# A change to a kernel

A Trainium2 kernel in raw Bass. Each change is traced through the code before it is run; then its result is given, and at the end why.

## The inputs

From the reference program:

~~~python
kernel_name = 'mk_flamingo_gated_d2_seqx_r4_9b6004'
~~~

The reference program's inputs, by name, type and shape:

~~~text
x: float32 [8, 256, 512]
ctx_2048: float32 [8, 256, 512]
g_xattn: float32 [2]
g_ffn: float32 [2]
L0_xattn_q_w: float32 [512, 512]
L0_xattn_q_b: float32 [512]
L0_xattn_k_w: float32 [512, 512]
L0_xattn_k_b: float32 [512]
L0_xattn_v_w: float32 [512, 512]
L0_xattn_v_b: float32 [512]
L0_xattn_k_img_w: float32 [512, 512]
L0_xattn_k_img_b: float32 [512]
L0_xattn_v_img_w: float32 [512, 512]
L0_xattn_v_img_b: float32 [512]
L0_xattn_o_w: float32 [512, 512]
L0_xattn_o_b: float32 [512]
L0_xattn_norm_q_w: float32 [512]
L0_xattn_norm_k_w: float32 [512]
L0_xattn_norm_k_img_w: float32 [512]
L0_ffn_w_gate: float32 [2048, 512]
L0_ffn_w_up: float32 [2048, 512]
L0_ffn_w_down: float32 [512, 2048]
L0_ffn_ln_weight: float32 [2048]
L1_xattn_Wq: float32 [512, 2048]
L1_xattn_Wk: float32 [512, 2048]
L1_xattn_Wv: float32 [512, 2048]
L1_xattn_Wo: float32 [2048, 512]
L1_ffn_ln1_w: float32 [512]
L1_ffn_ln2_w: float32 [512]
L1_ffn_kv_d_w: float32 [512, 128]
L1_ffn_q_d_w: float32 [512, 128]
L1_ffn_k_u_w: float32 [128, 256]
L1_ffn_v_u_w: float32 [128, 512]
L1_ffn_q_u_w: float32 [128, 256]
L1_ffn_rope_k_w: float32 [512, 256]
L1_ffn_rope_q_w: float32 [128, 256]
L1_ffn_o_w: float32 [512, 512]
L1_ffn_sh_gate: float32 [512, 256]
L1_ffn_sh_up: float32 [512, 256]
L1_ffn_sh_down: float32 [256, 512]
L1_ffn_r_gate: float32 [7, 512, 256]
L1_ffn_r_up: float32 [7, 512, 256]
L1_ffn_r_down: float32 [7, 256, 512]
L1_ffn_router_w: float32 [512, 7]
L1_ffn_router_b: float32 [7]
~~~

## The kernel

This version passes the check below. Parts that the changes do not touch are left out, as marked.

~~~python
from contextlib import ExitStack
import numpy as np
import concourse.bass as bass
from concourse import mybir
ALU = mybir.AluOpType
ACT = mybir.ActivationFunctionType
AX = mybir.AxisListType
F32 = mybir.dt.float32
F32R = mybir.dt.float32r
BF16 = mybir.dt.bfloat16
I32 = mybir.dt.int32
U32 = mybir.dt.uint32
P = 128
BATCH, SEQ, D = 8, 256, 512
TOK = BATCH * SEQ
TILES = TOK // P
TB = SEQ // P
C = D // P
NH = 16
# ... lines 20 to 30 left out
def wait_apart(eng, sem, value, begun):
    eng.wait_ge(sem, value)
# ... lines 33 to 53 left out
class Norm:
    def __init__(self, nc, tag, x, begun, place, stats=None):
        self.x, self.begun, self.given = x, begun, stats is not None
        self.agg, self.var, self.rstd, self.tmp = (
            place(nc.sbuf_tensor(f"{tag}_ln_{n}", [P, TILES, *shape], F32))
# ... lines 59 to 78 left out
class Picks:
    def __init__(self, nc, ctx):
        def sb(name, shape, dt=F32):
            return ctx.enter_context(nc.sbuf_tensor(f"picks_{name}", shape, dt, side="right"))
        self.pick, self.share, self.spread = sb("pick", [P, C, P], F32R), sb("share", [P, 2, D // NH]), sb("spread", [P, 2, P])
PER_WEIGHT = 8
# ... lines 85 to 95 left out
class Attention:
    def __init__(self, nc, ctx, tag, begun, ident, units, scale, turned_buffers, causal=False):
# ... lines 98 to 100 left out
        def sb(name, shape, dt=F32):
            return ctx.enter_context(nc.sbuf_tensor(f"{tag}_{name}", shape, dt))
        self.prob = sb("prob", [P, 2, 4, SEQ])
        self.prob_t = sb("prob_t", [P, turned_buffers, TB, 4, SEQ])
        self.peak, self.neg_peak, self.mass, self.inv_mass = (sb(n, [P, 2, 4]) for n in ("peak", "neg_peak", "mass", "inv_mass"))
        self.s_ps = ctx.enter_context(nc.psum_tensor(f"{tag}_s_ps", [P, 4, SEQ], F32))
# ... lines 107 to 110 left out
        self.s_ready, self.peak_found, self.peak_done, self.exp_done = sem("s_ready"), sem("peak_found"), sem("peak_done"), sem("exp_done")
# ... lines 112 to 118 left out
    def scores(self, pe, b, u, q_of, k_of, mask=None, ident_b=None):
        n, w = b * self.units + u, self.keys(u)
        for j in range(4):
            if j % 2 == 0:
                pe.wait_ge(self.exp_done, 2 * n - 1 + j // 2 if u > 0 else 2 * n)
            if mask is not None:
                pe.matmul(self.s_ps[:, j, w - P:w], ident_b, mask, start=True, stop=False, skip_group_check=True)
            mm = pe.matmul(self.s_ps[:, j, 0:w], q_of(u, j), k_of(u, j)[:, 0:w], start=mask is None, stop=True,
                           skip_group_check=mask is not None)
            if j % 2 == 1:
                mm.then_inc(self.s_ready, 1)
    def find_peak(self, dve, b, u, scale=None):
        n, w = b * self.units + u, self.keys(u)
        for half in range(2):
            js = slice(2 * half, 2 * half + 2)
            peak, neg_peak = self.peak[:, u % 2, js], self.neg_peak[:, u % 2, js]
            dve.wait_ge(self.s_ready, 2 * n + (half + 1))
            dve.tensor_reduce(peak, self.s_ps[:, js, 0:w], AX.X, ALU.max).then_inc(self.peak_found, 1)
            dve.wait_ge(self.peak_found, 2 * n + (half + 1))
            if scale is None:
                ins = dve.tensor_scalar(neg_peak, peak, -self.scale, None, ALU.mult)
            else:
                ins = dve.tensor_scalar(neg_peak, peak, scale, -1.0, ALU.mult, ALU.mult)
            ins.then_inc(self.peak_done, 1)
    def exponentials(self, act, b, u, scale=None):
        n, w = b * self.units + u, self.keys(u)
        act.wait_ge(self.t_ready, at(b, TB * self.units, TB * (u - 1)))
        for j in range(4):
            if j % 2 == 0:
                act.wait_ge(self.peak_done, 2 * n + (j // 2 + 1))
# ... lines 149 to 205 left out
def image_attention(nc, x_res, ident, begun, x_dram, ctx_t, w_t, rows, gate, handed, picks):
    tag = "a"
    HD = D // NH
# ... lines 209 to 213 left out
    PIECE = 1024
    PIECES = 3 * PER_WEIGHT
    PLACES_OF_STEPS = {-1: (0, 2, 1, 1, 2), 0: (2, 4, 2, 4, 6), 1: (1, 2, 1, 3, 4), 2: (1, 2, 1, 2, 3), 3: (0, 1, 0, 1, 2)}
    STEPS = {i: sum(n) for i, n in PLACES_OF_STEPS.items()}
    FIRST_STEP = {i: sum(n for j, n in STEPS.items() if j < i) for i in STEPS}
    with ExitStack() as ctx:
        def sb(name, shape, dt=F32):
            return ctx.enter_context(nc.sbuf_tensor(f"{tag}_{name}", shape, dt))
# ... lines 222 to 244 left out
        neg_peak = sb("neg_peak", [P, TB, P])
# ... lines 246 to 254 left out
        s_ps = ctx.enter_context(nc.psum_tensor(f"{tag}_s_ps", [P, 4, TB, SEQ], F32))
# ... lines 256 to 270 left out
        s_ready, peak_done, st_ready, exp_done = sem("s_ready"), sem("peak_done"), sem("st_ready"), sem("exp_done")
# ... lines 272 to 276 left out
        def here(s):
            return 0 <= s < BATCH
        TURNS = range(-2, BATCH)
        PLACES = (("mt", 0), ("xt0", 1), ("v0", 1), ("xt1", 1), ("v1", 1), ("q0", 1), ("m0", 0), ("q1", 1), ("kt0", 1),
# ... lines 281 to 300 left out
        def steps_of(i, place):
            if i not in STEPS:
                return range(0)
            first = FIRST_STEP[i] + sum(PLACES_OF_STEPS[i][:place])
# ... lines 305 to 314 left out
        def _(sp):
# ... lines 316 to 332 left out
            def load_piece(k):
# ... lines 334 to 339 left out
                cols = slice(n % PER_WEIGHT * PIECE, (n % PER_WEIGHT + 1) * PIECE)
                sp.dma_start(piece(k), handed.w_dram[n // PER_WEIGHT][:, cols]).then_inc(piece_in[r], 16)
            def store_piece(k):
                n = k - PIECES
                cols = slice(n % PER_WEIGHT * PIECE, (n % PER_WEIGHT + 1) * PIECE)
                sp.wait_ge(rounded, n + 1)
                sp.dma_start(handed.wq_dram[n // PER_WEIGHT][:, cols], piece(k).bitcast(BF16)[:, 0:PIECE]).then_inc(piece_out[buffer_of[k]], 16)
# ... lines 347 to 351 left out
            for i in STEPS:
                first = FIRST_STEP[i]
# ... lines 354 to 371 left out
            await_ready(sp, "q1", BATCH - 1)
# ... lines 373 to 376 left out
        def _(pool):
            def context_low(s):
                pool.wait_ge(ctx_hi_done, s + 1)
                if s > 0:
                    await_ready(pool, "v1", s - 1)
# ... lines 382 to 403 left out
            pool.memset(neg_peak[:, :, :], 0.0).then_inc(blanked, 1)
# ... lines 405 to 408 left out
            for j in range(4):
                if j > 0:
                    pool.wait_ge(picked, C * j)
                for c in range(C):
                    pool.affine_select(out=pick_f[:, c, :], in_=pick_f[:, c, :], compare_op=ALU.not_equal, fill=1.0,
                                       base=-(HD * j + c), pattern=[[0, P]], channel_multiplier=1).then_inc(picked, 1)
# ... lines 415 to 440 left out
        def _(pe):
# ... lines 442 to 463 left out
            def values(s, t):
                use(f"v{t}", s, projected(ctx_hi, ctx_lo, WV, t))
            def queries(s, t):
                if t == 0:
                    await_free(pe, "xt0", s)
                    await_free(pe, "xt1", s)
# ... lines 470 to 479 left out
            def turn_peaks(i):
                def emit(bank):
                    for t in range(TB):
                        mm = pe.transpose(bank[:, t * P:(t + 1) * P], neg_peak[:, t, :], ident[:, :])
                    return mm
                pe.wait_ge(peak_done, C * i + C)
                use("mt", i, emit)
            def scores(s, c):
                if c == 0:
                    if s > 0:
                        pe.wait_ge(exp_done, 2 * C * s)
                    for name in ("kt0", "kt1", "qt0", "qt1"):
                        await_free(pe, name, s)
                else:
                    pe.wait_ge(peak_done, C * s + c)
                for t in range(TB):
                    tok = slice(t * P, (t + 1) * P)
                    for n, (q, k) in enumerate(((qt_hi, kt_lo), (qt_hi, kt_hi), (qt_lo, kt_hi))):
                        for j in range(4):
                            mine = slice(HD * j, HD * (j + 1))
                            mm = pe.matmul(s_ps[:, j, t, :], q[mine, c, tok], k[mine, c, :], start=n == 0, stop=n == 2)
                mm.then_inc(s_ready, 1)
            def turned_scores(i, c):
                if c == 0:
                    pe.wait_ge(pick_done, 1)
                    await_free(pe, "mt", i)
                else:
                    pe.wait_ge(exp_done, 2 * (C * i + c))
                for t in range(TB):
                    tok = slice(t * P, (t + 1) * P)
                    for n, (k, q) in enumerate(((kt_lo, qt_hi), (kt_hi, qt_hi), (kt_hi, qt_lo))):
                        for j in range(4):
                            mine = slice(HD * j, HD * (j + 1))
                            pe.matmul(s_ps[:, j, t, :], k[mine, c, tok], q[mine, c, :], start=n == 0, stop=False)
                    for j in range(4):
                        mine = slice(HD * j, HD * (j + 1))
                        mm = pe.matmul(s_ps[:, j, t, :], pick[mine, c, :], peak_t[mine, :], start=False, stop=True)
                mm.then_inc(st_ready, 1)
            def weigh(i, c):
                n = C * i + c
                if c == 0:
                    await_free(pe, "v0", i)
                    await_free(pe, "v1", i)
# ... lines 523 to 525 left out
                for t in range(TB):
                    for j in range(4):
                        head = slice((4 * c + j) * HD, (4 * c + j + 1) * HD)
                        mm = pe.matmul(o_ps[HD * j:HD * (j + 1), c % 2, :], v[:, i % 2, t, head], prob[:, n % 2, j, t, :],
                                       start=t == 0, stop=t == TB - 1)
                mm.then_inc(w_ready, 1)
            def masses(i, h):
                def emit(bank):
                    for r in range(2):
                        n = C * i + 2 * h + r
                        for j in range(4):
                            mm = pe.matmul(bank[HD * j:HD * (j + 1), 0:SEQ], share[:, r, :], fold[:, n % 2, j, :], start=r == 0, stop=r == 1)
# ... lines 538 to 540 left out
            def inverses(i, h):
                def emit(bank):
                    for r in range(2):
                        mm = pe.matmul(bank[:, r * SEQ:(r + 1) * SEQ], spread_f[:, r, :], inv_mass[:, :], start=True, stop=True)
                    return mm
                await_free(pe, f"m{h}", i)
                use(f"n{h}", i, emit)
            def outputs(i, t):
                if t == 0:
                    pe.wait_ge(o_lo_done, 2 * i + 2)
                use(f"o{t}", i, projected(o_hi, o_lo, WO, t))
# ... lines 552 to 560 left out
            for i in TURNS:
                now, nxt = here(i), here(i + 1)
# ... lines 563 to 570 left out
                if nxt:
                    if i == -1:
                        pe.wait_ge(w_lo_done[WV], 1)
                    values(i + 1, 0)
# ... lines 575 to 580 left out
                if nxt:
                    values(i + 1, 1)
# ... lines 583 to 600 left out
                if now:
                    inverses(i, 0)
# ... lines 603 to 607 left out
                if nxt:
                    scores(i + 1, 0)
                if here(i + 2):
# ... lines 611 to 613 left out
                if nxt:
                    scores(i + 1, 1)
                if now:
                    inverses(i, 1)
                if here(i + 2):
                    keys(i + 2, 1)
                if nxt:
                    scores(i + 1, 2)
                if now:
                    if i == 0:
                        pe.wait_ge(w_lo_done[WO], 1)
                    outputs(i, 0)
                if nxt:
                    scores(i + 1, 3)
                if now:
                    outputs(i, 1)
        @block.scalar
        def _(act):
# ... lines 632 to 634 left out
            def context_high(s):
                act.wait_ge(ctx_in, 16 * s + 16)
                if s > 0:
                    await_ready(act, "v1", s - 1)
                act.activation(ctx_hi[:, :, :], ctx_f[:, :, :], ACT.Copy).then_inc(ctx_hi_done, 1)
            def peaks(i):
                await_ready(act, "mt", i)
                if i > 0:
                    act.wait_ge(st_ready, C * i)
                act.activation(peak_t[:, :], bank_of("mt", i)[:, 0:SEQ], ACT.Copy).then_inc(free_of("mt", i), 1)
            def x_high(s, t):
                await_ready(act, f"xt{t}", s)
                if s > 0:
                    await_ready(act, "q1", s - 1)
# ... lines 649 to 668 left out
            def exponentials(i, c):
# ... lines 670 to 674 left out
                for half in range(2):
                    js = slice(2 * half, 2 * half + 2)
                    act.activation(prob[:, n % 2, js], s_ps[:, js], ACT.Exp).then_inc(exp_done, 1)
# ... lines 678 to 682 left out
            def output_high(i, h):
                if h == 0 and i > 0:
                    await_ready(act, "o1", i - 1)
# ... lines 686 to 714 left out
            for i in TURNS:
                now, nxt = here(i), here(i + 1)
# ... lines 717 to 730 left out
                if i >= -1 and here(i + 2):
# ... lines 732 to 760 left out
        def _(dve):
# ... lines 762 to 765 left out
            def find_spread(s):
                kx_chain.turn((CHAIN + 2) * s)
                if here(s):
# ... lines 769 to 777 left out
            def normalise(s):
                if s > 0:
                    await_ready(dve, "xt1", s - 1)
# ... lines 781 to 783 left out
            def key_scales(s):
                if here(s + 1):
# ... lines 786 to 817 left out
            def value(s, t):
                biased(f"v{t}", s, v[:, s % 2, t, :], VB)
            def low(name, s, t, to, high, done):
                dve.wait_ge(done, TB * s + t + 1)
                cols = slice(t * P, (t + 1) * P)
                dve.tensor_tensor(to[:, :, cols], chunks(bank_of(f"{name}{t}", s)), f32(high[:, :, cols]),
                                  ALU.subtract).then_inc(free_of(f"{name}{t}", s), 1)
            def find_peak(s, c):
                dve.wait_ge(s_ready, C * s + c + 1)
                if s > 0:
                    await_ready(dve, "mt", s - 1)
                dve.tensor_reduce(neg_peak[:, :, c::HD].rearrange("p t j -> p j t"), s_ps[:, :, :, :], AX.X, ALU.max,
                                  negate=True).then_inc(peak_done, 1)
# ... lines 831 to 845 left out
            def find_spread_after(i):
                await_free(dve, "o1", i)
                for t in range(TB):
                    dve.bn_stats(handed.stats[:, i * TB + t, :], x_res[:, i * TB + t, :])
            def mean_magnitudes():
                await_ready(dve, "mean", 0)
                dve.tensor_reduce(total[:, :], bank_of("mean", 0)[:, 0:PIECES].rearrange("p (w k) -> p w k", w=3), AX.X,
# ... lines 853 to 871 left out
            for i in TURNS:
                now, nxt, after = here(i), here(i + 1), here(i + 2)
# ... lines 874 to 881 left out
                if nxt:
                    value(i + 1, 0)
                if i >= 0 and nxt:
                    low("xt", i + 1, 1, xt_lo, xt_hi, xt_hi_done)
                if nxt:
                    key_scales(i + 1)
                    value(i + 1, 1)
# ... lines 889 to 909 left out
                if nxt:
                    find_peak(i + 1, 0)
                if after:
                    key(i + 2, 0)
                if nxt:
                    find_peak(i + 1, 1)
# ... lines 916 to 919 left out
                if nxt:
                    find_peak(i + 1, 2)
                if now:
                    add_to_x(i, 0)
                if nxt:
                    find_peak(i + 1, 3)
# ... lines 926 to 928 left out
def quantised_ffn(nc, x_res, ident, begun, handed, ln_row, gate, cross, cross_w):
# ... lines 930 to 933 left out
    with ExitStack() as ctx:
        def sb(name, shape, dt=F32):
            return ctx.enter_context(nc.sbuf_tensor(f"b_{name}", shape, dt))
# ... lines 937 to 941 left out
        ident_b = sb("ident_b", [P, P], BF16)
# ... lines 943 to 973 left out
        def quarter(k):
            return slice(k * 512, (k + 1) * 512)
# ... lines 976 to 983 left out
        def _(pool):
            def weight(n, k):
# ... lines 986 to 988 left out
                cols = quarter(k)
                pool.tensor_tensor(hw[:, n % 2, cols], h[:, n % 2, cols], lnw[:, cols], ALU.mult).then_inc(hw_done, 1)
# ... lines 991 to 1011 left out
        def _(pe):
            def turn_x(j):
                pe.wait_ge(xq_done, j + 1)
                pe.wait_ge(xqt_done, j)
                for t in range(TB):
                    for c in range(C):
                        mm = pe.transpose(xt_ps[:, c, t, :], xq[:, t, c * P:(c + 1) * P], ident_b[:, :])
# ... lines 1019 to 1029 left out
            def turn_h(n):
                pe.wait_ge(hq_done, n + 1)
                pe.wait_ge(ht_copied, 2 * n)
                for k in range(FC):
                    mm = pe.transpose(ht_ps[:, k // 8, k % 8, :], hq[:, n % 2, k * P:(k + 1) * P], ident_b[:, :])
# ... lines 1035 to 1059 left out
        def _(act):
# ... lines 1061 to 1077 left out
            def square(n, k):
                m = n * NB + k
                act.wait_ge(h_done, m + 1)
                if m > 0:
                    act.wait_ge(squared, m)
                act.activation(junk[:, :], h[:, n % 2, quarter(k)], ACT.Square, accum_out=sq_sum[:, n % 2, k:k + 1]).then_inc(squared, 1)
# ... lines 1084 to 1097 left out
            for n in range(PERIODS):
                if tile(n):
                    silu(n, 0)
                    silu(n, 1)
                    square(n, 0)
# ... lines 1103 to 1107 left out
                if tile(n):
                    silu(n, 2)
                    silu(n, 3)
                    square(n, 1)
                    square(n, 2)
                    square(n, 3)
# ... lines 1114 to 1121 left out
        def _(dve):
            chain = Chain(dve, steps, begun)
            def find_x_scales(j):
                dve.wait_ge(xn_done, j * TB + TB)
                chain.step(dve.tensor_reduce(x_peak[:, :], xn[:, :, :], AX.X, ALU.max, apply_absolute_value=True))
# ... lines 1127 to 1147 left out
            def find_peak(n, half):
                dve.wait_ge(hw_done, n * NB + 2 * half + 2)
                chain.step(dve.tensor_reduce(h_peak[:, n % 2, half:half + 1], hw[:, n % 2, half * F // 2:(half + 1) * F // 2], AX.X, ALU.max,
                                             apply_absolute_value=True))
            def invert_deviation(n):
                one = slice(n % 2, n % 2 + 1)
                rstd, tmp, half = h_rstd[:, one], h_tmp[:, one], h_half[:, one]
                dve.wait_ge(squared, n * NB + NB)
                chain.step(dve.tensor_reduce(sq_all[:, one], sq_sum[:, n % 2, :], AX.X, ALU.add))
                chain.wait()
                dve.tensor_reduce(h_all[:, one], h_peak[:, n % 2, :], AX.X, ALU.max)
# ... lines 1159 to 1167 left out
            def find_scales(n):
                one = slice(n % 2, n % 2 + 1)
# ... lines 1170 to 1184 left out
            dve.tensor_copy(ident_b[:, :], ident[:, :]).then_inc(ident_done, 1)
# ... lines 1186 to 1193 left out
            for n in range(PERIODS):
# ... lines 1195 to 1210 left out
                if tile(n):
                    gated(n, 3)
                    find_peak(n, 0)
                    find_peak(n, 1)
# ... lines 1215 to 1223 left out
class CrossHanded:
    def __init__(self, nc, ctx):
        def sb(name, shape, dt=F32):
            return ctx.enter_context(nc.sbuf_tensor(f"bc_{name}", shape, dt, side="right"))
# ... lines 1228 to 1245 left out
    def find_spread(self, dve, chain, first, end):
        part = slice(first, end)
        for n in range(first, end):
# ... lines 1249 to 1255 left out
    def find_row_scales(self, dve, chain, first, end):
        part = slice(first, end)
        for n in range(first, end):
# ... lines 1259 to 1276 left out
def cross_attention(nc, x_res, ident, begun, handed, xnt_dram, ctx_t, w_t, gate, latent_w, latent_ln):
    HD = 2048 // NH
    GROUPS = NH // 4
    SCALE = float(HD) ** -0.5
# ... lines 1281 to 1284 left out
    with ExitStack() as ctx:
        def sb(name, shape, dt=F32):
            return ctx.enter_context(nc.sbuf_tensor(f"c_{name}", shape, dt))
# ... lines 1288 to 1297 left out
        v = sb("v", [P, 2, TB, 4 * HD])
# ... lines 1299 to 1309 left out
        def here(s):
            return 0 <= s < STEPS
        def turned(s):
            return 0 <= s < BATCH
        use_of = {("xt0", 0): 0, ("xt1", 0): 1}
        for s in TURNS:
            for name, ahead in (("f0", 1), ("f1", 1), ("f2", 1), ("f3", 1), ("f4", 1), ("xt0", 2), ("xt1", 2), ("f5", 1), ("o0", 0), ("o1", 0)):
                if turned(s + ahead) if name in ("xt0", "xt1") else here(s + ahead):
# ... lines 1318 to 1330 left out
        def _(sp):
# ... lines 1332 to 1336 left out
            def store_turned(s):
                await_free(sp, "xt0", s)
                await_free(sp, "xt1", s)
# ... lines 1340 to 1353 left out
            for s in range(1, STEPS):
# ... lines 1355 to 1365 left out
                if s == LATENT:
                    sp.dma_start(next_raw[:, :], latent_w[:, 0:sum(LATENT_PARTS)]).then_inc(latent_in, 16)
                    await_ready(sp, "xt1", BATCH - 1)
# ... lines 1369 to 1371 left out
        def _(pool):
# ... lines 1373 to 1378 left out
            def latent_low(n):
                pool.wait_ge(latent_hi_done, n + 1)
                await_ready(pool, "xt1", BATCH - 1)
# ... lines 1382 to 1385 left out
            for s in TURNS:
                if here(s):
                    att.normalise(pool, s, 0)
                    att.normalise(pool, s, 1)
                if here(s + 2):
# ... lines 1391 to 1395 left out
        def _(pe):
# ... lines 1397 to 1401 left out
            def heads(w, hi, lo, k):
                def emit(bank):
                    for h in range(2):
                        cols = slice((2 * k + h) * HD, (2 * k + h + 1) * HD)
                        for c in range(C):
                            mm = split_product(pe, bank[:, h * SEQ:(h + 1) * SEQ], (w[0][:, c, cols], w[1][:, c, cols]),
# ... lines 1408 to 1431 left out
            def values(s, t):
                if t == 0:
                    await_weights(s, WV)
                use(f"f{4 + t}", s, tokens((w_hi[WV], w_lo[WV]), ctx_hi, ctx_lo, t))
# ... lines 1436 to 1443 left out
            def scores(s, u):
                if u == 0:
                    await_free(pe, "f2", s)
                    await_free(pe, "f3", s)
                att.scores(pe, s, u, lambda u, j: qt[:, s % 2, j, u * P:(u + 1) * P], lambda u, j: kt[:, s % 2, j, :])
            def weigh(s):
                await_free(pe, "f4", s)
                await_free(pe, "f5", s)
                att.weigh(pe, s, 0, s % 2, lambda g_, j, t: v[:, s % 2, t, j * HD:(j + 1) * HD],
# ... lines 1453 to 1455 left out
            for s in TURNS:
                now, nxt = here(s), here(s + 1)
                if now:
                    scores(s, 0)
# ... lines 1460 to 1462 left out
                if now:
                    scores(s, 1)
# ... lines 1465 to 1470 left out
                if nxt:
                    values(s + 1, 0)
# ... lines 1473 to 1477 left out
                if nxt:
                    values(s + 1, 1)
# ... lines 1480 to 1485 left out
        def _(act):
            def weights_high(g, n):
# ... lines 1488 to 1490 left out
                if g > 0:
                    await_ready(act, ("f1", "f3", "f5", "o1")[n], g * BATCH - 1)
# ... lines 1493 to 1500 left out
            def inputs_high(s):
                if turned(s):
                    await_free(act, "xt0", s)
                    await_free(act, "xt1", s)
# ... lines 1505 to 1523 left out
            for s in TURNS:
                now = here(s)
                if now:
                    att.exponentials(act, s, 0)
                if here(s + 1) and (s + 1) % BATCH == 0:
# ... lines 1529 to 1543 left out
                if here(s + 2):
                    inputs_high(s + 2)
                if now:
                    if s > 0:
                        await_ready(act, "o1", s - 1)
                    att.output_high(act, s, 0, o_hi[:, :, :], att.o_ps[:, :, :].rearrange("p k (j q) -> p (k j) q", j=2))
                if here(s + 2):
# ... lines 1551 to 1556 left out
        def _(dve):
# ... lines 1558 to 1568 left out
            def normalise(s):
                await_ready(dve, "xt1", s - 1)
                handed.normalise(dve, x_res, s).then_inc(xn_done, 1)
            def row_stats(b):
                await_free(dve, "o1", STEPS - BATCH + b)
# ... lines 1574 to 1578 left out
            for s in TURNS:
                now, nxt = here(s), here(s + 1)
                if now:
                    att.find_peak(dve, s, 0)
# ... lines 1583 to 1598 left out
                if now:
                    att.find_peak(dve, s, 1)
# ... lines 1601 to 1641 left out
def latent_attention(nc, x_res, h_res, h_sq, ident, begun, handed, picks, w_dram, rope_dram):
    HD = D // NH
    RD = HD // 2
    HALF = NH * RD
    SCALE = float(HD) ** -0.5
# ... lines 1647 to 1652 left out
    PARTS = (*LATENT_PARTS, C * HALF, C * D // 2, C * D // 2)
    with ExitStack() as ctx:
        def sb(name, shape, dt=F32):
            return ctx.enter_context(nc.sbuf_tensor(f"d_{name}", shape, dt))
# ... lines 1657 to 1665 left out
        mask_f, mask, ident_b = sb("mask_f", [P, P]), sb("mask", [P, P], BF16), sb("ident_b", [P, P], BF16)
# ... lines 1667 to 1670 left out
        kf, qf = sb("kf", [P, TB, NH, HD]), sb("qf", [P, TB, NH, HD])
# ... lines 1672 to 1677 left out
        neg_peak = sb("neg_peak", [P, TB, P])
        peak_t = sb("peak_t", [P, SEQ], F32R)
        s_ps = ctx.enter_context(nc.psum_tensor("d_s_ps", [P, 4, 512], F32))
# ... lines 1681 to 1697 left out
        kt_hi_done, qt_hi_done = sem("kt_hi_done"), sem("qt_hi_done")
        s_ready, peak_done, st_ready, exp_done, cut_done, w_ready = (
            sem(n) for n in ("s_ready", "peak_done", "st_ready", "exp_done", "cut_done", "w_ready"))
        o_raw_done, o_hi_done, o_lo_done, squared = (sem(n) for n in ("o_raw_done", "o_hi_done", "o_lo_done", "squared"))
        block = ctx.enter_context(nc.Block())
        def here(s):
            return 0 <= s < BATCH
        TURNS = range(-2, BATCH)
        PLACES = (("lq", 1), ("lk", 1), ("mt", 0), ("q0", 1), ("q1", 1), ("k0", 1), ("k1", 1), ("m0", 0), ("v0", 1), ("v1", 1),
                  ("qt0", 1), ("qt1", 1), ("n0", 0), ("kt0", 1), ("kt1", 1), ("m1", 0), ("xt0", 2), ("xt1", 2), ("n1", 0),
                  ("o0", 0), ("o1", 0))
        use_of = {}
        for i in TURNS:
            for name, ahead in PLACES:
                if here(i + ahead):
                    use_of[name, i + ahead] = len(use_of)
        def bank_of(name, s):
            return ring[:, use_of[name, s] % BANKS, :]
        def free_of(name, s):
# ... lines 1717 to 1721 left out
        def raw_of(k):
            first = sum(PARTS[:k])
            if k == OUT:
                return raw_b[:, :]
            return v[:, 1].rearrange("p t d -> p (t d)") if k == REST else raw_a[:, first:first + PARTS[k]]
        def cols_of(k):
            first = sum(PARTS[:k])
            return w_dram[:, first:first + PARTS[k]]
# ... lines 1730 to 1741 left out
        def _(pool):
# ... lines 1743 to 1745 left out
            def inputs_low(s):
                pool.wait_ge(at_hi_done, s + 1)
                if s > 0:
                    await_ready(pool, "k1", s - 1)
# ... lines 1750 to 1780 left out
            pool.memset(neg_peak[:, :, :], 0.0).then_inc(blanked, 1)
# ... lines 1782 to 1787 left out
            for i in TURNS:
                now, nxt = here(i), here(i + 1)
# ... lines 1790 to 1809 left out
                if i >= -1 and here(i + 2):
# ... lines 1811 to 1814 left out
        def _(pe):
# ... lines 1816 to 1830 left out
            def latents(name, s):
                if name == "lq":
                    pe.wait_ge(at_lo_done, s + 1)
                bank, w = claim(name, s), parts["q_d" if name == "lq" else "kv_d"]
# ... lines 1835 to 1838 left out
            def from_latents(n, t, w, bank):
                tok = slice(t * P, (t + 1) * P)
                return split_product(pe, bank, (lat_hi[:, n, tok], lat_lo[:, n, tok]), w, True, True)
            def queries(s, t):
                await_free(pe, "lq", s)
                from_latents(1, t, parts["q_u"], claim(f"q{t}", s)).then_inc(ring_ready, 1)
            def keys(s, t):
                await_free(pe, "lk", s)
# ... lines 1847 to 1852 left out
            def values(s, t):
                from_latents(0, t, parts["v_u"], claim(f"v{t}", s)).then_inc(ring_ready, 1)
            def turn_queries(s, t):
                pe.wait_ge(q_rotated, TB * s + t + 1)
                turn(f"qt{t}", s, heads(qf, t))
            def turn_keys(s, t):
# ... lines 1859 to 1865 stand in the diff
                mm.then_inc(ring_ready, 1)
            def scores(s, c):
                if c == 0:
                    if s > 0:
# ... lines 1870 to 1888 stand in the diff
                else:
                    pe.wait_ge(exp_done, 2 * (C * i + c))
                for t in range(TB - 1, -1, -1):
                    tok = slice(t * P, (t + 1) * P)
                    cols = slice(t * P, t * P + SEQ)
                    for n, (k, q) in enumerate(((kt_lo, qt_hi), (kt_hi, qt_hi), (kt_hi, qt_lo))):
                        for j in range(4):
                            mine = slice(HD * j, HD * (j + 1))
                            pe.matmul(s_ps[:, j, cols], k[mine, c, tok], q[mine, c, :], start=n == 0, stop=False)
                    for j in range(4):
                        mine = slice(HD * j, HD * (j + 1))
                        mm = pe.matmul(s_ps[:, j, cols], pick[mine, c, :], peak_t[mine, :], start=False, stop=True)
                mm.then_inc(st_ready, 1)
            def weigh(i, c):
                n = C * i + c
                if c == 0:
                    await_free(pe, "v0", i)
                    await_free(pe, "v1", i)
# ... lines 1907 to 1909 left out
                for t in range(TB):
                    for j in range(4):
                        head = slice((4 * c + j) * HD, (4 * c + j + 1) * HD)
                        mm = pe.matmul(o_ps[HD * j:HD * (j + 1), c % 2, t * P:], v[:, i % 2, t, head],
                                       prob[:, n % PROBS, j, t * SEQ:SEQ + t * P], start=t == 0, stop=t == TB - 1)
                mm.then_inc(w_ready, 1)
            def masses(i, h):
                bank = claim(f"m{h}", i)
                for r in range(2):
                    n = C * i + 2 * h + r
                    for t in range(TB):
                        for j in range(4):
                            mm = pe.matmul(bank[HD * j:HD * (j + 1), t * P:SEQ], share[:, r, :], prob[:, n % PROBS, j, t * SEQ:SEQ + t * P],
                                           start=r == 0 and t == 0, stop=r == 1 and t == TB - 1)
                mm.then_inc(ring_ready, 1)
            def inverses(i, h):
                await_free(pe, f"m{h}", i)
                bank = claim(f"n{h}", i)
                for r in range(2):
                    mm = pe.matmul(bank[:, r * SEQ:(r + 1) * SEQ], spread_f[:, r, :], inv_mass[:, :], start=True, stop=True)
                mm.then_inc(ring_ready, 1)
            def outputs(i, t, half):
                bank = claim(f"o{t}", i) if half == 0 else bank_of(f"o{t}", i)
                pe.wait_ge(o_lo_done, 2 * i + 1 + half)
                for c in (2 * half, 2 * half + 1):
                    mm = split_product(pe, bank, (o_hi[:, c, t * P:(t + 1) * P], o_lo[:, c, t * P:(t + 1) * P]),
                                       [w[:, c, :] for w in parts["o"]], c == 0, c == C - 1)
                if half == 1:
                    mm.then_inc(ring_ready, 1)
            pe.wait_ge(begun, 1)
            pe.wait_ge(blanked, 2)
            for i in TURNS:
                now, nxt, after = here(i), here(i + 1), here(i + 2)
                if nxt:
                    latents("lq", i + 1)
                    latents("lk", i + 1)
# ... lines 1946 to 1963 left out
                    weigh(i, 1)
                    masses(i, 0)
                if nxt:
                    values(i + 1, 0)
                if now:
                    turned_scores(i, 3)
                    weigh(i, 2)
                if nxt:
                    values(i + 1, 1)
                    turn_queries(i + 1, 0)
                    turn_queries(i + 1, 1)
                if now:
                    inverses(i, 0)
                if nxt:
                    turn_keys(i + 1, 0)
                    turn_keys(i + 1, 1)
                if now:
                    weigh(i, 3)
                    masses(i, 1)
# ... lines 1983 to 1990 stand in the diff
                    scores(i + 1, 0)
                if now:
# ... lines 1993 to 2010 stand in the diff
                act.wait_ge(w_in[k], 16)
                act.activation(split_of(k, 0), raw_of(k), ACT.Copy).then_inc(w_hi_done[k], 1)
            def normalise(s):
                if s * TB >= FIRST:
                    act.wait_ge(scales_done, 1)
# ... lines 2016 to 2024 left out
            def inputs_high(s):
                for t in range(TB):
                    await_free(act, f"xt{t}", s)
                if s > 0:
                    await_ready(act, "k1", s - 1)
                act.activation(at_hi[:, :, :], at_f[:, :, :], ACT.Copy).then_inc(at_hi_done, 1)
            def latent_high(name, s):
                await_ready(act, name, s)
                if s > 0:
                    await_ready(act, "q1" if name == "lq" else "v1", s - 1)
                act.activation(lat_hi[:, name == "lq", :], bank_of(name, s)[:, 0:SEQ], ACT.Copy).then_inc(lat_hi_done, 1)
            def peaks(i):
                await_ready(act, "mt", i)
                if i > 0:
                    act.wait_ge(st_ready, C * i)
                act.activation(peak_t[:, :], bank_of("mt", i)[:, 0:SEQ], ACT.Copy).then_inc(free_of("mt", i), 1)
# ... lines 2041 to 2047 left out
            def value(s, t):
                await_ready(act, f"v{t}", s)
                if s == 1:
                    act.wait_ge(w_lo_done[REST], 1)
                act.activation(v[:, s % 2, t, :], bank_of(f"v{t}", s), ACT.Copy).then_inc(free_of(f"v{t}", s), 1)
# ... lines 2053 to 2055 left out
            def exponentials(i, c):
# ... lines 2057 to 2062 left out
                for half in range(2):
                    js = slice(2 * half, 2 * half + 2)
                    act.activation(prob[:, n % PROBS, js], s_ps[:, js, 0:CAUSAL], ACT.Exp, scale=SCALE).then_inc(exp_done, 1)
# ... lines 2066 to 2070 left out
            def output_high(i, h):
                if h == 0 and i > 0:
                    await_ready(act, "o1", i - 1)
                await_free(act, f"n{h}", i)
                act.activation(o_hi[:, 2 * h:2 * h + 2, :], o_f[:, :, :], ACT.Copy).then_inc(o_hi_done, 1)
            def square(i, t):
                n = i * TB + t
                await_free(act, f"o{t}", i)
                if n > 0:
                    act.wait_ge(squared, n)
                act.activation(junk[:, :], h_res[:, n, :], ACT.Square, accum_out=h_sq[:, n:n + 1]).then_inc(squared, 1)
            normalise(0)
            inputs(0, 0)
            inputs(0, 1)
            inputs_high(0)
            weights_high(ROPE)
            normalise(1)
            for i in TURNS:
# ... lines 2089 to 2094 stand in the diff
                if nxt:
                    plain("q", i + 1, 0, qf)
                if now:
                    exponentials(i, 0)
                if nxt:
                    plain("q", i + 1, 1, qf)
# ... lines 2101 to 2108 left out
                    weights_high(REST)
                if now:
                    exponentials(i, 2)
                    output_raw(i, 0)
                if nxt:
                    value(i + 1, 0)
                if now:
                    exponentials(i, 3)
                if nxt:
                    value(i + 1, 1)
                    for t in range(TB):
                        turned_high("qt", i + 1, t, qt_hi, qt_hi_done)
                if now:
                    output_high(i, 0)
                if nxt:
                    for t in range(TB):
                        turned_high("kt", i + 1, t, kt_hi, kt_hi_done)
                if now:
                    output_raw(i, 1)
                if i >= -1 and after:
                    inputs(i + 2, 0)
                    inputs(i + 2, 1)
                    inputs_high(i + 2)
                if now:
                    output_high(i, 1)
                if here(i + 3) and i >= -1:
# ... lines 2135 to 2141 stand in the diff
            def scale_inputs(s):
                dve.wait_ge(y_done, TB * s + TB)
                if s > 0:
                    await_ready(dve, "xt1", s - 1)
                if s * TB == FIRST:
                    dve.wait_ge(scales_done, 1)
# ... lines 2148 to 2150 left out
            def latent_low(name, s):
                dve.wait_ge(lat_hi_done, 2 * s + (1 if name == "lq" else 2))
                n = name == "lq"
                dve.tensor_tensor(lat_lo[:, n, :], bank_of(name, s)[:, 0:SEQ], f32(lat_hi[:, n, :]), ALU.subtract).then_inc(free_of(name, s), 1)
            def low(name, s, t, to, high, done):
                dve.wait_ge(done, TB * s + t + 1)
                cols = slice(t * P, (t + 1) * P)
# ... lines 2158 to 2168 stand in the diff
                    await_ready(dve, f"n{1 - h}", i - 1 + h)
                dve.reciprocal(inv_mass[:, :], bank_of(f"m{h}", i)[:, 0:SEQ]).then_inc(free_of(f"m{h}", i), 1)
            def divide(i, h):
                await_ready(dve, f"n{h}", i)
                dve.wait_ge(o_raw_done, 2 * i + h + 1)
                dve.tensor_tensor(o_f[:, :, :], o_f[:, :, :], bank_of(f"n{h}", i).rearrange("p (r q) -> p r q", r=2),
                                  ALU.mult).then_inc(free_of(f"n{h}", i), 1)
            def add_to_y(i, t):
                await_ready(dve, f"o{t}", i)
                y = h_res[:, i * TB + t, :]
                dve.tensor_tensor(y, bank_of(f"o{t}", i), y, ALU.add).then_inc(free_of(f"o{t}", i), 1)
            scale_inputs(0)
            dve.wait_ge(masked, 1)
            dve.tensor_copy(mask[:, :], mask_f[:, :])
            dve.tensor_copy(ident_b[:, :], ident[:, :]).then_inc(mask_done, 1)
            for i in TURNS:
                now, nxt, after = here(i), here(i + 1), here(i + 2)
                if nxt:
                    latent_low("lq", i + 1)
                    latent_low("lk", i + 1)
# ... lines 2189 to 2199 left out
                        low("qt", i + 1, t, qt_lo, qt_hi, qt_hi_done)
                if now:
                    divide(i, 0)
                if nxt:
                    for t in range(TB):
# ... lines 2205 to 2218 stand in the diff
                    add_to_y(i, 1)
def expert_ffn(nc, x_res, h_res, h_sq, ident, begun, w_dram, ln_row, router_dram, bias_dram, gate, out, rows_dram, pairs_dram):
    ROUTED = w_dram.shape[0] - 1
    I = w_dram.shape[2] // (3 * C)
    IC = I // P
    W = w_dram.shape[2]
    UP = 2 * C * I
    SLOTS = 8
    TOPK = 2
    PAIRS = TOPK * TOK
# ... lines 2229 to 2237 left out
    with ExitStack() as ctx:
        def sb(name, shape, dt=F32):
            return ctx.enter_context(nc.sbuf_tensor(f"e_{name}", shape, dt))
# ... lines 2241 to 2251 left out
        prob, first, second, mask = (sb(n, [P, TILES, SLOTS]) for n in ("prob", "first", "second", "mask"))
# ... lines 2253 to 2274 left out
        before, ones, row_no = (spare[:, HOT + k * P:HOT + (k + 1) * P] for k in range(2, 5))
# ... lines 2276 to 2422 left out
        def _(pe):
# ... lines 2424 to 2446 left out
            def find_places():
# ... lines 2448 to 2450 left out
                picked = mask[:, :, :].rearrange("p n e -> p (n e)")
# ... lines 2452 to 2472 left out
            def up(n):
# ... lines 2474 to 2482 left out
                for ps, side, ready in ((g_ps, w[0], g_ready), (u_ps, w[1], u_ready)):
                    for k in range(IC):
                        for c in range(C):
                            cols = slice(k * P, (k + 1) * P)
                            mm = split_product(pe, ps[:, n % 2, k * SEQ:(k + 1) * SEQ], (side[0][:, c, cols], side[1][:, c, cols]),
                                               (hi[:, c, :], lo[:, c, :]), c == 0, c == C - 1)
                    mm.then_inc(ready, 1)
            def down(n):
# ... lines 2491 to 2497 left out
                for t in range(TB):
                    for k in range(IC):
                        tok = slice(t * P, (t + 1) * P)
# ... lines 2501 to 2618 left out
        def _(dve):
# ... lines 2620 to 2628 left out
            def split_low(b):
                for t in range(TB):
                    here = slice(t * P, (t + 1) * P)
                    dve.wait_ge(rt_hi_done, TB * b + t + 1)
                    dve.tensor_tensor(rt_lo[:, b, :, here], chunks((t_ps, d_ps)[b % 2][:, t, :]), f32(rt_hi[:, b, :, here]),
# ... lines 2634 to 2643 left out
            def choose():
                dve.wait_ge(prob_in, BATCH)
                dve.wait_ge(numbered, 1)
                for value, hot_one in ((best, first), (next_best, second)):
                    step(dve.tensor_reduce(value[:, :], prob[:, :, :], AX.X, ALU.max))
                    step(dve.tensor_tensor(place[:, :, :], prob[:, :, :], spread(value), ALU.is_equal))
                    step(dve.tensor_tensor(place[:, :, :], place[:, :, :], rank[:, :, :], ALU.mult))
                    step(dve.tensor_reduce(spot[:, :], place[:, :, :], AX.X, ALU.max))
                    step(dve.tensor_tensor(hot_one[:, :, :], place[:, :, :], spread(spot), ALU.is_equal))
                    if hot_one is first:
                        step(dve.scalar_tensor_tensor(prob[:, :, :], first[:, :, :], -2.0, prob[:, :, :], ALU.mult, ALU.add))
                dve.tensor_tensor(mask[:, :, :], first[:, :, :], second[:, :, :], ALU.add).then_inc(mask_done, 1)
# ... lines 2656 to 2662 left out
            def lay_out():
# ... lines 2664 to 2678 left out
                dve.tensor_tensor(run_a[:, :, :], first[:, :, :], tot[:, :, :], ALU.mult)
                step(dve.tensor_tensor(run_b[:, :, :], second[:, :, :], tot[:, :, :], ALU.mult))
                dve.tensor_reduce(dest[:, 0:TILES], run_a[:, :, :], AX.X, ALU.add)
                step(dve.tensor_reduce(dest[:, TILES:], run_b[:, :, :], AX.X, ALU.add))
# ... lines 2683 to 2688 left out
                step(dve.tensor_reduce(expert_f[:, :], passed[:, :, :], AX.X, ALU.add))
# ... lines 2690 to 2758 left out
            def rows_low(n):
                j = n - FIRST
                for t in range(TB):
                    here = slice(t * P, (t + 1) * P)
# ... lines 2763 to 2765 left out
                    dve.tensor_tensor(xt_lo[:, j % 2, :, here], chunks(t_ps[:, t, :]), f32(xt_hi[:, j % 2, :, here]),
# ... lines 2767 to 2902 left out
def kernel(**inputs):
# ... lines 2904 to 2906 left out
    arrays = layouts({name: np.asarray(value) for name, value in inputs.items()})
    a = {name: nc.dram_tensor(name, value.shape, mybir.dt.from_np(value.dtype), kind="ExternalInput").ap() for name, value in arrays.items()}
# ... lines 2909 to 2912 left out
~~~

## The check

Each version is built for the chip and then run in the instruction-level simulator with its race detector on. The run must end, and the outputs must be finite and agree with the reference within bounds. A version can fail by a data race, a semaphore race, a deadlock, NaN or inf, wrong values, a read of memory that it has not written, or a refusal by the build. The simulator fills memory that was never written with NaN and refuses most reads of bytes that still belong to an earlier tile. The race detector takes semaphore waits and drains, with what follows from them, as order. Queue order serves between TensorE's matmuls and transposes, except in the row-tile case below; on another engine it does not order a compute instruction's write after an earlier compute instruction's read, whatever the distance. It also counts as data races, when nothing orders them, two engines on one PSUM bank and 32-partition quadrant, reads included; two matmuls from different row tiles of one tiling mode into one bank and quadrant; and two Pool instructions in which different Q7 cores both read or both write the same 16 partitions, the cores being counted from each operand's start partition. A wait on an engine's compute instruction covers its earlier compute instructions. Most reads of SBUF or PSUM bytes last written under another tensor's name are refused, padding included.

## Change 1, to the kernel above

~~~diff
--- before.py
+++ after.py
@@ -1859,7 +1859,7 @@
                 pe.wait_ge(k_rotated, TB * s + t + 1)
                 turn(f"kt{t}", s, heads(kf, t))
             def turn_peaks(i):
-                pe.wait_ge(peak_done, C * i + C)
+                pe.wait_ge(peak_done, TB * (C * i + C))
                 bank = claim("mt", i)
                 for t in range(TB):
                     mm = pe.transpose(bank[:, t * P:(t + 1) * P], neg_peak[:, t, :], ident[:, :])
@@ -1870,19 +1870,20 @@
                         pe.wait_ge(exp_done, 2 * C * s)
                     for name in ("kt0", "kt1", "qt0", "qt1"):
                         await_free(pe, name, s)
-                else:
-                    pe.wait_ge(peak_done, C * s + c)
-                for t in range(TB):
+                for t in (1, 0):
                     tok = slice(t * P, (t + 1) * P)
-                    cols = slice(t * P, t * P + SEQ)
+                    first = (1 - t) * SEQ
+                    cols = slice(first, first + SEQ)
+                    if c > 0:
+                        pe.wait_ge(peak_done, TB * (C * s + c) - t)
                     for n, (q, k) in enumerate(((qt_hi, kt_lo), (qt_hi, kt_hi), (qt_lo, kt_hi))):
                         for j in range(4):
                             mine = slice(HD * j, HD * (j + 1))
                             pe.matmul(s_ps[:, j, cols], q[mine, c, tok], k[mine, c, :], start=n == 0, stop=n == 2)
                     for j in range(4):
-                        mm = pe.matmul(s_ps[:, j, 2 * t * P:(2 * t + 1) * P], ident_b[:, :], mask[:, :], start=False, stop=True,
+                        mm = pe.matmul(s_ps[:, j, first + t * P:first + (t + 1) * P], ident_b[:, :], mask[:, :], start=False, stop=True,
                                        skip_group_check=True)
-                mm.then_inc(s_ready, 1)
+                    mm.then_inc(s_ready, 1)
             def turned_scores(i, c):
                 if c == 0:
                     await_free(pe, "mt", i)
@@ -1983,8 +1984,6 @@
                 if after:
                     turn_inputs(i + 2, 0)
                     turn_inputs(i + 2, 1)
-                if now:
-                    inverses(i, 1)
                 if nxt:
                     if i == -1:
                         pe.wait_ge(mask_done, 1)
@@ -1993,18 +1992,23 @@
                     if i == 0:
                         pe.wait_ge(w_lo_done[OUT], 1)
                         pe.wait_ge(w_lo_done[REST], 1)
+                    if nxt:
+                        inverses(i, 1)
                     outputs(i, 0, 0)
+                if nxt:
+                    scores(i + 1, 1)
+                if now:
+                    outputs(i, 1, 0)
+                    if not nxt:
+                        inverses(i, 1)
+                if nxt:
+                    scores(i + 1, 2)
+                if now:
                     outputs(i, 0, 1)
                 if nxt:
-                    scores(i + 1, 1)
-                if now:
-                    outputs(i, 1, 0)
-                if nxt:
-                    scores(i + 1, 2)
+                    scores(i + 1, 3)
                 if now:
                     outputs(i, 1, 1)
-                if nxt:
-                    scores(i + 1, 3)
         @block.scalar
         def _(act):
             def weights_high(k):
@@ -2089,6 +2093,9 @@
                 now, nxt, after = here(i), here(i + 1), here(i + 2)
                 if nxt:
                     latent_high("lq", i + 1)
+                if here(i - 1):
+                    square(i - 1, 1)
+                if nxt:
                     latent_high("lk", i + 1)
                 if now:
                     peaks(i)
@@ -2135,7 +2142,7 @@
                     normalise(i + 3)
                 if now:
                     square(i, 0)
-                    square(i, 1)
+            square(BATCH - 1, 1)
         @block.vector
         def _(dve):
             chain = Chain(dve, steps, begun)
@@ -2158,11 +2165,13 @@
                 dve.tensor_tensor(to[:, :, cols], chunks(bank_of(f"{name}{t}", s)), f32(high[:, :, cols]),
                                   ALU.subtract).then_inc(free_of(f"{name}{t}", s), 1)
             def find_peak(s, c):
-                dve.wait_ge(s_ready, C * s + c + 1)
                 if s > 0:
                     await_ready(dve, "mt", s - 1)
-                dve.tensor_reduce(neg_peak[:, 0, c::HD], s_ps[:, :, 0:P], AX.X, ALU.max, negate=True)
-                dve.tensor_reduce(neg_peak[:, 1, c::HD], s_ps[:, :, P:P + SEQ], AX.X, ALU.max, negate=True).then_inc(peak_done, 1)
+                n = TB * (C * s + c)
+                dve.wait_ge(s_ready, n + 1)
+                dve.tensor_reduce(neg_peak[:, 1, c::HD], s_ps[:, :, 0:SEQ], AX.X, ALU.max, negate=True).then_inc(peak_done, 1)
+                dve.wait_ge(s_ready, n + 2)
+                dve.tensor_reduce(neg_peak[:, 0, c::HD], s_ps[:, :, SEQ:SEQ + P], AX.X, ALU.max, negate=True).then_inc(peak_done, 1)
             def invert(i, h):
                 await_ready(dve, f"m{h}", i)
                 if 2 * i + h > 0:
@@ -2205,14 +2214,15 @@
                         low("kt", i + 1, t, kt_lo, kt_hi, kt_hi_done)
                 if now:
                     invert(i, 1)
+                if nxt:
+                    find_peak(i + 1, 0)
+                if now:
                     divide(i, 1)
                 if nxt:
-                    find_peak(i + 1, 0)
                     find_peak(i + 1, 1)
+                    find_peak(i + 1, 2)
                 if now:
                     add_to_y(i, 0)
-                if nxt:
-                    find_peak(i + 1, 2)
                 if nxt:
                     find_peak(i + 1, 3)
                 if now:
~~~

### Trace

1. The diff, hunk by hunk.
 - turn_peaks: threshold on `peak_done` becomes `TB * (C * i + C)`.
 - scores: t runs 1 then 0. Halves of `s_ps` move to 0:256 (t=1) and 256:512 (t=0). The `peak_done` wait moves inside the t loop, and `s_ready` is raised once per half.
 - PE turn: `inverses(i, 1)` moves behind `scores(i + 1, 0)`, or behind `outputs(i, 1, 0)` in the last turn. Outputs and scores interleave differently.
 - Activation: `square(i, 1)` moves into the next turn, with a last call after the loop.
 - find_peak: two waits on `s_ready` and two increments of `peak_done`. Column ranges are 0:256 and 256:384.
 - Vector turn: find_peak, divide and add_to_y are reordered.

2. Counts of `peak_done`, with TB = 256/128 = 2 and C = 4. find_peak(0, 0) raises it to 1 and 2, find_peak(0, 3) to 7 and 8. turn_peaks(0) waits for 2 * 4 = 8, and turn_peaks(7) for 2 * 32 = 64, which is the total of 8 * 4 * 2. In scores(0, 1), t=1 waits for 2 * 1 - 1 = 1 and t=0 waits for 2. The first increment of a chunk belongs to its t=1 reduction, so each PE wait matches the half that it is about to overwrite. The counts agree.

3. Counts of `s_ready`. scores(0, 0) raises it to 1 after t=1 and 2 after t=0. find_peak(0, 0) has n = 0 and waits for 1, then 2. find_peak(7, 3) has n = 62 and waits for 63 and 64. One engine raises it and the thresholds rise with it, so no different increments can meet one wait.

4. Column ranges. For t=1, `first` is 0, `cols` is 0:256, and the mask goes to 128:256, the diagonal block. For t=0, `first` is 256, `cols` is 256:512, and the mask goes to 256:384. The Vector engine reads 0:256 for `neg_peak[:, 1, ...]` and 256:384 for `neg_peak[:, 0, ...]`. Columns 384:512 are future keys and are not read. Both reads cover bytes written by this chunk, in bounds of the 512 columns. Values and first reads are sound.

5. Accumulation flags. Does `start=n == 0` of the t=0 half damage the t=1 half? The clear covers bits of the whole 2 KiB bank, not data, and the t=1 group has already had its mask added, since PE matmuls complete in program order. The t=0 mask with `start=False` finds bits set by its own three products. No sum is lost.

6. Banks. `s_ps = ctx.enter_context(nc.psum_tensor("d_s_ps", [P, 4, 512], F32))` gives 512 * 4 = 2048 bytes per j, which is one PSUM bank in size. Both halves of a given j therefore lie in one bank, t=1 in the lower 1 KiB and t=0 in the upper. Can the Vector engine read one half while the PE writes the other?
 First trip, scores(0, 0): the t=1 matmuls and masks are issued, and the last mask raises `s_ready` to 1. The next PE instructions are the t=0 matmuls with c = 0, where `if c > 0:` skips the wait. They write `s_ps[:, 0..3, 256:512]` at once.
 On the Vector engine, `dve.wait_ge(s_ready, n + 1)` passes at 1, and `dve.tensor_reduce(neg_peak[:, 1, c::HD], s_ps[:, :, 0:SEQ], ...)` reads all four banks on all 128 partitions. Nothing makes the t=0 matmuls wait for that reduction, and nothing makes the reduction wait for them. The reduction of 0:256 awaits only 1, while the t=0 writes finish at 2.

7. Does another wait order that pair? PE's next wait on `peak_done` is in scores(0, 1), after all the t=0 writes of scores(0, 0). For c = 1, t=0 waits for 2, which covers only chunk 0's reductions, not chunk 1's first reduction. That reduction raises `peak_done` to 3, for which the PE waits only before chunk 2's t=1 half. So every chunk has the unordered pair. A second pair is of the same kind: scores(0, 1) with t=1 starts at `peak_done` 1 and writes 0:256, while the Vector engine may still be reading 256:384 of chunk 0 for the second increment. That also shares each bank.

8. Do disjoint columns excuse it? The Trainium skill's PSUM page states that a TensorE write and a VectorE read in the same bank and 32-partition quadrant collide even at disjoint columns, and that the guard belongs by bank and quadrant. Output partitions are all 128 on both sides, so every quadrant is shared. If the tensor were placed half a bank off, the four-bank reduction would still share banks with the t=0 writes. The earlier form raised `s_ready` once after both halves, and took `peak_done` once after both reductions; that ordering is what the new form removes.

9. The moved `inverses(i, 1)`. In the last turn it stands after `outputs(i, 0, 0)` and `outputs(i, 1, 0)`, which claim o0 and o1, although n1 precedes them in PLACES. Only half 1 of outputs raises `ring_ready`, so the increments still come n1, o0, o1. The body of claim and the value of BANKS are left out, so bank reuse there stays open, but no printed line shows a fault.

10. A circular wait? In a middle turn the Vector engine runs invert(i, 1), find_peak 0, divide(i, 1), find_peak 1 and 2, add_to_y(i, 0), find_peak 3, add_to_y(i, 1). The PE runs scores 0, inverses, outputs(0, 0), scores 1, outputs(1, 0), scores 2, outputs(0, 1), scores 3, outputs(1, 1). Each Vector wait has its PE source earlier: divide needs inverses, after scores 0. outputs(0, 1) needs `o_lo_done` 2i + 2, whose chain starts from divide, ahead of find_peak 1. scores 3 needs find_peak 2, ahead of add_to_y(i, 0). No cycle appears in the printed lines.

11. The moved `square`. For i = 1 it calls square(0, 1) with n = 1 after square(0, 0), and `act.wait_ge(squared, n)` remains consecutive. square(7, 1) after the loop is the last, n = 15. It awaits o1 freed, so the residual tile is final. This place closes.

12. Weighing: the counts, columns, flags and orders hold, but the halves of `s_ps` share banks while the PE writes one and the Vector engine reads the other with no order between them. The pair already occurs in the first chunk and follows from the waits on every schedule. The forecast is a data race, a PSUM bank conflict between the t=0 score matmuls and the t=1 peak reduction.

Verdict before the run: it fails with a data race (chance of passing: 4 in 100).

### Result

The version failed with a data race.

~~~text
PsumBankConflict: PSUM bank conflict (core 0): DVE READ(d_s_ps) and the earlier PE WRITE(d_s_ps) both use PSUM bank 0, partitions 0-31, and nothing orders them: the earlier instruction is PE instruction #10092 and engine DVE is only synchronized with PE instructions through #10083.
Prior Instruction I-19516 :  PE Matmult out=[dt.float32@d_s_ps_set+256:[[2048, 128], [1, 256]]] in=[dt.float32r@d_kt_hi_set:[[1024, 32], [1, 256]], dt.float32r@d_qt_lo_set:[[1024, 32], [1, 128]]] start_tensor_calc=False stop_tensor_calc=True tile_size=(32, 128) tile_position=(0, 0) 
Current Instruction I-24083 : DVE TensorReduce wait:S[d_s_ready]>=1 out=[dt.float32@d_neg_peak_set+128:[[256, 128], [32, 4]]] in=[dt.float32@d_s_ps_set:[[2048, 128], [512, 4], [1, 256]]] op=AluOpType.max axis=AxisListType.X negate=True  update:S[d_peak_done]++1
~~~

## Why change 1 failed

Another version passed the same check. Against the failing version (the hunks that bear on the fault; 7 others are left out):

~~~diff
--- before.py
+++ after.py
@@ -1859,7 +1859,7 @@
                 pe.wait_ge(k_rotated, TB * s + t + 1)
                 turn(f"kt{t}", s, heads(kf, t))
             def turn_peaks(i):
-                pe.wait_ge(peak_done, TB * (C * i + C))
+                pe.wait_ge(peak_done, C * i + C)
                 bank = claim("mt", i)
                 for t in range(TB):
                     mm = pe.transpose(bank[:, t * P:(t + 1) * P], neg_peak[:, t, :], ident[:, :])
@@ -1870,20 +1870,19 @@
                         pe.wait_ge(exp_done, 2 * C * s)
                     for name in ("kt0", "kt1", "qt0", "qt1"):
                         await_free(pe, name, s)
-                for t in (1, 0):
+                else:
+                    pe.wait_ge(peak_done, C * s + c)
+                for t in range(TB):
                     tok = slice(t * P, (t + 1) * P)
-                    first = (1 - t) * SEQ
-                    cols = slice(first, first + SEQ)
-                    if c > 0:
-                        pe.wait_ge(peak_done, TB * (C * s + c) - t)
+                    cols = slice(t * P, t * P + SEQ)
                     for n, (q, k) in enumerate(((qt_hi, kt_lo), (qt_hi, kt_hi), (qt_lo, kt_hi))):
                         for j in range(4):
                             mine = slice(HD * j, HD * (j + 1))
                             pe.matmul(s_ps[:, j, cols], q[mine, c, tok], k[mine, c, :], start=n == 0, stop=n == 2)
                     for j in range(4):
-                        mm = pe.matmul(s_ps[:, j, first + t * P:first + (t + 1) * P], ident_b[:, :], mask[:, :], start=False, stop=True,
+                        mm = pe.matmul(s_ps[:, j, 2 * t * P:(2 * t + 1) * P], ident_b[:, :], mask[:, :], start=False, stop=True,
                                        skip_group_check=True)
-                    mm.then_inc(s_ready, 1)
+                mm.then_inc(s_ready, 1)
             def turned_scores(i, c):
                 if c == 0:
                     await_free(pe, "mt", i)
@@ -2165,13 +2158,11 @@
                 dve.tensor_tensor(to[:, :, cols], chunks(bank_of(f"{name}{t}", s)), f32(high[:, :, cols]),
                                   ALU.subtract).then_inc(free_of(f"{name}{t}", s), 1)
             def find_peak(s, c):
+                dve.wait_ge(s_ready, C * s + c + 1)
                 if s > 0:
                     await_ready(dve, "mt", s - 1)
-                n = TB * (C * s + c)
-                dve.wait_ge(s_ready, n + 1)
-                dve.tensor_reduce(neg_peak[:, 1, c::HD], s_ps[:, :, 0:SEQ], AX.X, ALU.max, negate=True).then_inc(peak_done, 1)
-                dve.wait_ge(s_ready, n + 2)
-                dve.tensor_reduce(neg_peak[:, 0, c::HD], s_ps[:, :, SEQ:SEQ + P], AX.X, ALU.max, negate=True).then_inc(peak_done, 1)
+                dve.tensor_reduce(neg_peak[:, 0, c::HD], s_ps[:, :, 0:P], AX.X, ALU.max, negate=True)
+                dve.tensor_reduce(neg_peak[:, 1, c::HD], s_ps[:, :, P:P + SEQ], AX.X, ALU.max, negate=True).then_inc(peak_done, 1)
             def invert(i, h):
                 await_ready(dve, f"m{h}", i)
                 if 2 * i + h > 0:
~~~

The message's rule, which the Trainium skill's PSUM page also states: two engines on one bank and 32-partition quadrant must be ordered, reads and disjoint columns included.

`s_ps` is `[P, 4, 512]` in F32, so both 256-column halves of one j fill a single 2 KiB bank. After the t=1 masks, `mm.then_inc(s_ready, 1)` now fires inside the t loop. For c = 0 the PE goes straight on to the t=0 products in `s_ps[:, j, 256:512]`, because `if c > 0:` skips the wait. The Vector engine passes `dve.wait_ge(s_ready, n + 1)` at 1 and reduces `s_ps[:, :, 0:SEQ]`.

The message names this pair: the matmul at `d_s_ps_set+256` and the reduction waiting for `S[d_s_ready]>=1`. #10083 is likely the last t=1 mask; nine matmuls later, #10092 is the j=0 product of qt_lo with kt_hi.

The repair puts `mm.then_inc(s_ready, 1)` back after both halves, and one `peak_done` increment after both reductions, awaited before either half of the next chunk. The kernel before the change was protected in the same way. This orders every access, a real cure. A chip would be harmed: the page measured this collision to raise `PSUM_COLLISION`, with mostly wrong data read.

The trace in hindsight. The forecast was right. Step 6 decided it, with step 8 supplying the bank rule; the message names exactly the pair of step 6, in the first chunk. The second pair of step 7, the next chunk's t=1 writes at `peak_done` 1 against the read of 256:384, is real by the printed waits but was not reported; the passing version lacks it, since scores waits for `C * s + c`, raised only after both reductions. Step 9 left bank reuse open because the body of claim and BANKS are unprinted, and step 10 judged only printed lines. The result settles neither, as the run stopped at the conflict.

To carry over. When a handshake between TensorE and a reading engine is split into parts of one PSUM tensor, work out in bytes whether the parts share a bank and quadrant; if they do, disjoint columns do not replace an ordering wait.
